# A change to a kernel

A Trainium2 kernel in Tile. Each change is traced through the code before it is run; then its result is given, and at the end why.

## The inputs

The reference program's inputs, by name, type and shape:

~~~text
x: float32 [4, 512, 512]
ctx_1024: float32 [4, 512, 256]
L0_xattn_Wq: float32 [128, 256]
L0_xattn_bq: float32 [128]
L0_xattn_Wk: float32 [128, 256]
L0_xattn_bk: float32 [128]
L0_ffn_ln1_w: float32 [512]
L0_ffn_ln2_w: float32 [512]
L0_ffn_wq: float32 [512, 2048]
L0_ffn_wk: float32 [512, 2048]
L0_ffn_wv: float32 [512, 2048]
L0_ffn_wo: float32 [2048, 512]
L0_ffn_gate_w: float32 [16, 512]
L0_ffn_eg_w: float32 [16, 352, 512]
L0_ffn_eu_w: float32 [16, 352, 512]
L0_ffn_ed_w: float32 [16, 512, 352]
L0_ffn_sg_w: float32 [704, 512]
L0_ffn_su_w: float32 [704, 512]
L0_ffn_sd_w: float32 [512, 704]
~~~

## The kernel

This version passes the check below.

~~~python
import math
from contextlib import ExitStack
import concourse.bass as bass
import concourse.tile as tile
from concourse import mybir
from concourse.masks import make_identity
from concourse._compat import with_exitstack
F16 = mybir.dt.float16
F32 = mybir.dt.float32
I32 = mybir.dt.int32
U32 = mybir.dt.uint32
AF = mybir.ActivationFunctionType
ALU = mybir.AluOpType
AX = mybir.AxisListType
P = 128
B, S, D = 4, 512, 512
T = B * S
C = D // P
NT = S // P
CC = 256 // P
H, HD = 16, 128
G = 8
HG = H // G
GW = HG * HD
E, K, I = 16, 6, 352
SI = 704
G2 = 2 * I
IP = 3 * P
SR = SI - 5 * P
SCAP = 6
XN = 8
ON = 61
LB = T // P
NS = E * SCAP
XB = XN * P + 1
YX = XB + NS * P
WS = 256.0
HS = 16.0
VS = 64.0
PS = 4096.0
GS = 8.0
LAG = 1
MLAG = 2
PSC = 1.0 / (HS * WS)
@with_exitstack
def xattn_moe_block_kernel(ctx: ExitStack, tc: tile.TileContext, x, ctxT, wqkx, bqk, ln1, ln2,
                           wqk, wv, wo, gate, ew0, ew1, ed, sgu, sd, out, stop=None):
    nc = tc.nc
    const = ctx.enter_context(tc.tile_pool(name="const", bufs=1))
    hpool = ctx.enter_context(tc.tile_pool(name="hpool", bufs=4))
    dram = ctx.enter_context(tc.tile_pool(name="dram", bufs=1, space=bass.MemoryType.DRAM))
    psum = ctx.enter_context(tc.tile_pool(name="psum", bufs=1, space=bass.MemoryType.PSUM))
    NB = dict(a=2, s=4, w=2)
    def bank(tag, name):
        return psum.tile([P, 512], F32, tag=tag, name=name, bufs=NB[tag])
    def split(hi, lo, src, scale):
        nc.scalar.activation(hi, src, AF.Copy, scale=scale)
        nc.vector.scalar_tensor_tensor(lo, src, scale, hi, ALU.mult, ALU.subtract)
    def split1(hi, lo, src):
        nc.scalar.activation(hi, src, AF.Copy)
        nc.vector.tensor_tensor(lo, src, hi, ALU.subtract)
    def mm3(o, terms, start=True, stop=True):
        n = len(terms)
        for j, (lh, ll, rh, rl) in enumerate(terms):
            nc.tensor.matmul(o, lh, rh, start=start and j == 0, stop=False)
            nc.tensor.matmul(o, lh, rl, start=False, stop=False)
            nc.tensor.matmul(o, ll, rh, start=False, stop=stop and j == n - 1)
    def flip(o, i):
        return nc.sync.dma_start_transpose(out=o, in_=i)
    def after(ins, first):
        tc.add_manual_dep(ins.ins, first.ins.name,
                          mybir.DependencyInfo(mybir.DependencyClass.NoSync, mybir.DependencyReason.DATA),
                          reason="order on the queue")
    mhalf = const.tile([P, NT], F32, name="mhalf")
    nc.vector.memset(mhalf, -0.5)
    def rsqrt(o, v, eps):
        n = o.shape[1]
        nc.vector.tensor_scalar(o, v, eps, None, ALU.add)
        nc.gpsimd.tensor_tensor(o, o, mhalf[:, :n], ALU.pow)
    ident = const.tile([P, P], F32, name="ident")
    make_identity(nc, ident)
    big16 = const.tile([P, P], F16, name="big16")
    nc.vector.tensor_scalar(big16, ident, 32768.0, None, ALU.mult)
    tri = const.tile([P, P], F32, name="tri")
    neg16 = const.tile([P, P], F16, name="neg16")
    nc.gpsimd.memset(tri, 1.0)
    nc.gpsimd.affine_select(out=tri, in_=tri, pattern=[[1, P]], compare_op=ALU.is_gt, fill=0.0,
                            base=0, channel_multiplier=-1)
    nc.vector.tensor_scalar(neg16, tri, -60000.0, None, ALU.mult)
    su = const.tile([P, P], F16, name="su")
    nc.vector.tensor_copy(su, tri)
    onesm = const.tile([P, P], F16, name="onesm")
    nc.vector.memset(onesm, 1.0)
    ones16 = const.tile([1, S], F16, name="ones16")
    nc.vector.memset(ones16, 16.0)
    ln2b = const.tile([P, D], F32, name="ln2b")
    nc.sync.dma_start(ln2b, ln2.partition_broadcast(P))
    nc.vector.tensor_scalar(ln2b, ln2b, HS, None, ALU.mult)
    ioi = const.tile([P, E], I32, name="ioi")
    nc.gpsimd.iota(ioi, pattern=[[1, E]], base=0, channel_multiplier=0)
    ioe = const.tile([P, E], F32, name="ioe")
    nc.vector.tensor_copy(ioe, ioi)
    kp1 = const.tile([P, K], F32, name="kp1")
    nc.vector.tensor_scalar(kp1, ioe[:, :K], 1.0, None, ALU.add)
    ebase = const.tile([P, E], F32, name="ebase")
    nc.vector.tensor_scalar(ebase, ioe, float(T), None, ALU.mult)
    tokid = const.tile([P, B * NT], I32, name="tokid")
    nc.gpsimd.iota(tokid, pattern=[[P, B * NT]], base=0, channel_multiplier=1)
    iop = const.tile([P, 1], F32, name="iop")
    nc.vector.tensor_copy(iop, tokid[:, 0:1])
    hid_d = [dram.tile([P, NT, D], F32, name=f"hid_d{b}") for b in range(B)]
    x1_d = [dram.tile([P, NT, D], F32, name=f"x1_d{b}") for b in range(B)]
    wqk_d = [dram.tile([P, 2048], F16, name=f"wqk_d{h}") for h in range(H)]
    wv_d = [dram.tile([P, 8 * GW], F16, name=f"wv_d{g}") for g in range(G)]
    wo_d = [dram.tile([P, 2 * HG * D], F16, name=f"wo_d{g}") for g in range(G)]
    h2_d = dram.tile([T + 1, 2 * D], F16, name="h2_d")
    r_d = [dram.tile([P, NT, D], F32, name=f"r_d{b}") for b in range(B)]
    l_d = dram.tile([(E * LB + 1) * P, 1], I32, name="l_d")
    y_d = dram.tile([YX + (ON - XN) * P, D], F32, name="y_d")
    dumi = const.tile([P, E * LB + 1], I32, name="dumi")
    nc.vector.memset(dumi, T)
    nc.gpsimd.dma_start(l_d.rearrange("(p n) o -> p (n o)", p=P), dumi)
    zrow = const.tile([1, 2 * D], F16, name="zrow")
    nc.vector.memset(zrow, 0.0)
    nc.gpsimd.dma_start(h2_d[T:T + 1, :], zrow)
    nc.gpsimd.dma_start(y_d[XN * P:XB, :], zrow.bitcast(F32))
    g32 = const.tile([P, C * E], F32, name="g32")
    nc.sync.dma_start(g32, gate)
    gtp = const.tile([P, 2, C, E], F16, name="gtp")
    gtf = gtp.rearrange("p a c e -> p a (c e)")
    split(gtf[:, 0], gtf[:, 1], g32, WS)
    cw = const.tile([P, B * NT, K], F32, name="cw")
    tid = const.tile([P, B * NT, K], F32, name="tid")
    slot = const.tile([P, B * NT, K], F32, name="slot")
    slotu = const.tile([P, B * NT, K], U32, name="slotu")
    macc = const.tile([P, E], F16, name="macc0")
    nc.vector.memset(macc, 0.0)
    scat = []
    hT = [None] * B
    h2T = [None] * B
    rp = ctx.enter_context(tc.tile_pool(name="rp", bufs=1))
    bctx = ctx.enter_context(ExitStack())
    def bpool(name, bufs=2):
        return bctx.enter_context(tc.tile_pool(name=name, bufs=bufs, reuse_waits="tile"))
    actx = ctx.enter_context(ExitStack())
    ap_ = actx.enter_context(tc.tile_pool(name="ap", bufs=1, side="right", reuse_waits="tile"))
    at_ = actx.enter_context(tc.tile_pool(name="at", bufs=2, side="right", reuse_waits="tile"))
    asm = actx.enter_context(tc.tile_pool(name="asm", bufs=4, side="right", reuse_waits="tile"))
    stg = bpool("stg")
    wp = bpool("wp")
    wg = bpool("wg")
    hq = bpool("hq")
    vp = bpool("vp")
    he = bpool("he")
    ht = bpool("ht")
    bsm = bpool("bsm", 5)
    xp = bpool("xp")
    x2p = bpool("x2p", 1)
    ln1b = ap_.tile([P, D], F32, name="ln1b")
    nc.sync.dma_start(ln1b, ln1.partition_broadcast(P))
    nc.vector.tensor_scalar(ln1b, ln1b, HS, None, ALU.mult)
    wx32 = at_.tile([P, 2 * CC * P], F32, tag="f32", name="wx32")
    nc.sync.dma_start(wx32, wqkx.rearrange("p a c d -> p (a c d)"))
    wxp = ap_.tile([P, 2, 2 * CC * P], F16, name="wxp")
    split(wxp[:, 0], wxp[:, 1], wx32, WS)
    bx32 = at_.tile([1, 2 * P], F32, tag="f32", name="bx32")
    nc.sync.dma_start(bx32, bqk)
    bxp = ap_.tile([1, 2, 2 * P], F16, name="bxp")
    split(bxp[:, 0], bxp[:, 1], bx32, WS)
    def norm(src, scale, eps):
        st = asm.tile([P, 6], F32, name="st")
        nc.vector.bn_stats(st, src)
        mv = asm.tile([P, 2], F32, name="mv")
        nc.vector.bn_aggr(mv, st)
        rs = asm.tile([P, 1], F32, name="rs")
        rsqrt(rs, mv[:, 1:2], eps)
        if scale != 1.0:
            nc.vector.tensor_scalar(rs, rs, scale, None, ALU.mult)
        nb = asm.tile([P, 1], F32, name="nb")
        nc.vector.scalar_tensor_tensor(nb, mv[:, 0:1], -1.0, rs, ALU.mult, ALU.mult)
        return rs, nb
    def xattn(b):
        ct32 = ap_.tile([P, CC, S], F32, name="ct32")
        nc.sync.dma_start(ct32, ctxT[b])
        xt = ap_.tile([P, NT, D], F32, name="xt")
        nc.sync.dma_start(xt, x[b].rearrange("(t p) d -> p t d", p=P))
        ctp = ap_.tile([P, 2, CC, S], F16, name="ctp")
        split(ctp[:, 0], ctp[:, 1], ct32, HS)
        qk = []
        for a in range(2):
            ps = bank("a", f"xq{b}_{a}")
            w0 = [a * CC * P + c * P for c in range(CC)]
            mm3(ps, [(wxp[:, 0, w0[c]:w0[c] + P], wxp[:, 1, w0[c]:w0[c] + P],
                      ctp[:, 0, c, :], ctp[:, 1, c, :]) for c in range(CC)], stop=False)
            nc.tensor.matmul(ps, bxp[:, 0, a * P:(a + 1) * P], ones16, start=False, stop=False)
            nc.tensor.matmul(ps, bxp[:, 1, a * P:(a + 1) * P], ones16, start=False, stop=True)
            t = ap_.tile([P, 2, S], F16, name=f"xqk{a}")
            split(t[:, 0], t[:, 1], ps, PSC)
            qk.append(t)
        n = [0]
        def tmp(nm, dt):
            n[0] += 1
            f = dt is F32
            if b == 0 and n[0] // 2 % 2:
                return he.tile([P, S] if f else [P, NT, 2, P], dt, tag="pe3" if f else "pn3", name=nm)
            return at_.tile([P, S] if f else [P, NT, 2, P], dt, tag="f32" if f else "f16", name=nm)
        def pair(t):
            f = t.rearrange("p k a q -> p (k a q)")
            return f, f[:, :S], f[:, S:]
        yield
        lnp = ap_.tile([P, 2 * C, S], F16, name="lnp")
        ptp = ap_.tile([P, 2 * C, S], F16, name="ptp")
        for m in range(NT):
            ml = slice(m * P, (m + 1) * P)
            ps = bank("s", f"en{b}_{m}")
            mm3(ps, [(qk[0][:, 0, ml], qk[0][:, 1, ml], qk[1][:, 0], qk[1][:, 1])])
            nm = asm.tile([P, 1], F32, name="nm")
            nc.vector.tensor_reduce(nm, ps, AX.X, ALU.max, negate=True)
            pm = tmp("pm", F32)
            sm = asm.tile([P, 1], F32, name="sm")
            nc.scalar.activation(pm, ps, AF.Exp, bias=nm, accum_out=sm)
            rc = asm.tile([P, 1], F32, name="rc")
            nc.vector.reciprocal(rc, sm)
            nc.vector.tensor_scalar(rc, rc, PS, None, ALU.mult)
            pn, hi, lo = pair(tmp("pn", F16))
            split(hi, lo, pm, rc)
            flip(ptp[:, :, ml], pn)
            yield
            rs, nb = norm(xt[:, m, :], WS, 1e-5)
            lx = tmp("lx", F32)
            nc.gpsimd.tensor_scalar(lx, xt[:, m, :], rs, nb, ALU.mult, ALU.add)
            lh, hi, lo = pair(tmp("lh", F16))
            split1(hi, lo, lx)
            flip(lnp[:, :, ml], lh)
            yield
        hT[b] = hpool.tile([P, 2 * C, S], F16, tag="hT", name=f"hT{b}")
        for t in range(NT):
            ps = bank("w", f"xm{b}_{t}")
            tl = slice(t * P, (t + 1) * P)
            xv = xt[:, t, :]
            mm3(ps, [(lnp[:, c, tl], lnp[:, C + c, tl], ptp[:, c], ptp[:, C + c]) for c in range(C)])
            nc.vector.scalar_tensor_tensor(xv, ps, 1.0 / (WS * PS), xv, ALU.mult, ALU.add)
            nc.sync.dma_start(x1_d[b][:, t, :], xv)
            rs, nb = norm(xv, 1.0, 1e-5)
            yield
            hd = tmp("hd", F32)
            nc.gpsimd.tensor_scalar(hd, xv, rs, nb, ALU.mult, ALU.add)
            hh, hi, lo = pair(tmp("hh", F16))
            ms = asm.tile([P, 1], F32, name="ms")
            nc.scalar.activation(hi, hd, AF.Square, scale=1.0 / math.sqrt(D), accum_out=ms)
            nc.sync.dma_start(hid_d[b][:, t, :], hd)
            if stop == "A":
                nc.sync.dma_start(out[b, tl], hd)
            r3 = asm.tile([P, 1], F32, name="r3")
            rsqrt(r3, ms, 1e-6)
            yield
            hn = tmp("hn", F32)
            nc.vector.scalar_tensor_tensor(hn, hd, r3, ln1b, ALU.mult, ALU.mult)
            split1(hi, lo, hn)
            flip(hT[b][:, :, tl], hh)
            yield
    if stop == "A":
        for b in range(B):
            for _ in xattn(b):
                pass
        return
    for _ in xattn(0):
        pass
    shx = {}
    def shared_pool():
        actx.close()
        sp = ctx.enter_context(tc.tile_pool(name="sp", bufs=1, side="right", reuse_waits="tile"))
        shw = shx["w"] = sp.tile([P, 2, C * 2 * SI], F16, name="shw")
        sdw = shx["d"] = sp.tile([P, 2, 6 * D], F16, name="sdw")
        for j in range(0, C * 2 * SI, 1024):
            pieces.append((shw[:, :, j:min(j + 1024, C * 2 * SI)], sgu[:, j:min(j + 1024, C * 2 * SI)]))
        for j in range(0, 6 * D, 1024):
            pieces.append((sdw[:, :, j:j + 1024], sd[:, j:j + 1024]))
    def fetch(b, pool, tag, n, src, scr, nm):
        w = pool.tile([P, 2, n], F16, tag=tag, name=f"{nm}_{b}")
        if b > 0:
            nc.gpsimd.dma_start(w.rearrange("p a n -> p (a n)"), scr)
            return w
        st_ = stg.tile([P, 1024], F32, tag="st", name=f"{nm}_st")
        nc.sync.dma_start(st_[:, :n], src)
        split(w[:, 0], w[:, 1], st_[:, :n], WS)
        nc.gpsimd.dma_start(scr, w.rearrange("p a n -> p (a n)"))
        return w
    pieces = []
    def shared_weights():
        if pieces:
            dst, src = pieces.pop(0)
            st_ = stg.tile([P, 1024], F32, tag="st", name="shst")
            n = src.shape[1]
            nc.gpsimd.dma_start(st_[:, :n], src)
            split(dst[:, 0], dst[:, 1], st_[:, :n], WS)
    def scatter(n):
        while scat and n:
            tt, k = scat.pop(0)
            ins = nc.gpsimd.indirect_dma_start(
                out=l_d, out_offset=bass.IndirectOffsetOnAxis(ap=slotu[:, tt, k:k + 1], axis=0),
                in_=tokid[:, tt:tt + 1], in_offset=None)
            tc.declare_no_dep(ins.ins, group="scat", reason="the slots differ")
            tc.add_to_no_dep_group("scat", ins.ins)
            scats.append(ins)
            n -= 1
    scats = []
    zz = {}
    def route1(b, x2):
        ms = bsm.tile([P, NT], F32, name="rms")
        for t in range(NT):
            sq = xp.tile([P, D], F16, name="rsq", bufs=1)
            nc.scalar.activation(sq, x2[:, t, :], AF.Square, scale=1.0 / math.sqrt(D),
                                 accum_out=ms[:, t:t + 1])
        rr = bsm.tile([P, NT], F32, name="rrs")
        rsqrt(rr, ms, 1e-6)
        h2T[b] = hpool.tile([P, 2 * C, S], F16, tag="hT", name=f"h2T{b}")
        for t in range(NT):
            tt = b * NT + t
            tl = slice(t * P, (t + 1) * P)
            h2 = xp.tile([P, D], F32, name="h2", bufs=1)
            nc.vector.scalar_tensor_tensor(h2, x2[:, t, :], rr[:, t:t + 1], ln2b, ALU.mult, ALU.mult)
            h2p = xp.tile([P, 2 * D], F16, name="h2p")
            split1(h2p[:, :D], h2p[:, D:], h2)
            nc.sync.dma_start(h2_d[tt * P:(tt + 1) * P, :], h2p)
            zz["flip"] = flip(h2T[b][:, :, tl], h2p)
            x1t = xp.tile([P, D], F32, name="x1t", bufs=1)
            nc.sync.dma_start(x1t, x1_d[b][:, t, :])
            nc.gpsimd.tensor_tensor(x1t, x1t, x2[:, t, :], ALU.add)
            nc.sync.dma_start(r_d[b][:, t, :], x1t)
    def route2(b):
        lg = bank("w", f"lg{b}")
        for t in range(NT):
            tl = slice(t * P, (t + 1) * P)
            n = 0
            for c in range(C):
                for a in range(2):
                    for e in range(2):
                        nc.tensor.matmul(lg[:, t * E:(t + 1) * E], h2T[b][:, a * C + c, tl], gtp[:, e, c, :],
                                         start=n == 0, stop=n == 15)
                        n += 1
        bs = slice(b * NT, (b + 1) * NT)
        lgv = lg[:, :NT * E].rearrange("p (t e) -> p t e", e=E)
        mx = rp.tile([P, NT], F32, name="gmx", bufs=1)
        nc.vector.tensor_reduce(mx, lgv, AX.X, ALU.max)
        pr = rp.tile([P, NT, E], F32, name="gpr", bufs=1)
        nc.vector.tensor_tensor(pr, lgv, mx.unsqueeze(2).to_broadcast([P, NT, E]), ALU.subtract)
        nc.scalar.activation(pr, pr, AF.Exp, scale=PSC)
        sm = rp.tile([P, NT], F32, name="gsm", bufs=1)
        nc.vector.tensor_reduce(sm, pr, AX.X, ALU.add)
        rc = rp.tile([P, NT], F32, name="grc", bufs=1)
        nc.vector.reciprocal(rc, sm)
        nc.vector.tensor_tensor(pr, pr, rc.unsqueeze(2).to_broadcast([P, NT, E]), ALU.mult)
        v8 = rp.tile([P, NT, 8], F32, name="v8", bufs=1)
        i8 = rp.tile([P, NT, 8], U32, name="i8", bufs=1)
        for t in range(NT):
            nc.vector.max(v8[:, t, :], pr[:, t, :])
            nc.vector.max_index(i8[:, t, :], v8[:, t, :], pr[:, t, :])
        sv = rp.tile([P, NT], F32, name="gsv", bufs=1)
        nc.vector.tensor_reduce(sv, v8[:, :, :K], AX.X, ALU.add)
        rv = rp.tile([P, NT], F32, name="grv", bufs=1)
        nc.vector.reciprocal(rv, sv)
        ix = rp.tile([P, NT, K], F32, name="ix", bufs=1)
        nc.vector.tensor_copy(ix, i8[:, :, :K])
        oh = rp.tile([P, NT * K, E], F32, name="oh", bufs=1)
        nc.vector.tensor_tensor(
            oh, ix.rearrange("p t k -> p (t k)").unsqueeze(2).to_broadcast([P, NT * K, E]),
            ioe.unsqueeze(1).to_broadcast([P, NT * K, E]), ALU.is_equal)
        mf = rp.tile([P, NT, E], F32, name="mf", bufs=1)
        nc.vector.tensor_reduce(mf, oh.rearrange("p (t k) e -> p t e k", k=K), AX.X, ALU.add)
        mm = rp.tile([P, NT, E], F16, name="mm", bufs=1)
        nc.vector.tensor_copy(mm, mf)
        cs = mf
        for sft in (1, 2, 4, 8):
            nx = rp.tile([P, NT, E], F32, name="rcs", bufs=2)
            nc.vector.tensor_copy(nx[:, :, :sft], cs[:, :, :sft])
            nc.vector.tensor_tensor(nx[:, :, sft:], cs[:, :, sft:], cs[:, :, :E - sft], ALU.add)
            cs = nx
        nc.vector.tensor_tensor(cs, cs, mf, ALU.mult)
        nc.vector.tensor_tensor(pr, pr, rv.unsqueeze(2).to_broadcast([P, NT, E]), ALU.mult)
        zz[b] = oh, mm, cs, pr
    def route3(b):
        nonlocal macc
        oh, mm, cs, pr = zz[b]
        bs = slice(b * NT, (b + 1) * NT)
        rk = bank("w", f"rk{b}")
        for t in range(NT):
            o = rk[:, t * E:(t + 1) * E]
            nc.tensor.matmul(o, su, mm[:, t, :], start=True, stop=False)
            nc.tensor.matmul(o, onesm, macc, start=False, stop=True)
            m2 = const.tile([P, E], F16, name=f"macc{b}_{t}")
            nc.vector.tensor_tensor(m2, macc, mm[:, t, :], ALU.add)
            macc = m2
        rb = rp.tile([P, NT, E], F32, name="rb", bufs=1)
        nc.vector.tensor_tensor(rb, rk[:, :NT * E].rearrange("p (t e) -> p t e", e=E),
                                ebase.unsqueeze(1).to_broadcast([P, NT, E]), ALU.add)
        o4 = oh.rearrange("p (t k) e -> p t k e", k=K)
        w4 = rp.tile([P, NT * K, E], F32, name="w4", bufs=1)
        for t in range(NT):
            nc.vector.tensor_tensor(o4[:, t], cs[:, t, :].unsqueeze(1).to_broadcast([P, K, E]),
                                    kp1.unsqueeze(2).to_broadcast([P, K, E]), ALU.is_equal)
        for dst, val in ((slot, rb), (cw, pr)):
            for t in range(NT):
                nc.vector.tensor_tensor(w4[:, t * K:(t + 1) * K, :], o4[:, t],
                                        val[:, t, :].unsqueeze(1).to_broadcast([P, K, E]), ALU.mult)
            nc.vector.tensor_reduce(dst[:, bs, :].rearrange("p t k -> p (t k)"), w4, AX.X, ALU.add)
        nc.vector.tensor_tensor(w4, oh, ioe.unsqueeze(1).to_broadcast([P, NT * K, E]), ALU.mult)
        nc.vector.tensor_reduce(tid[:, bs, :].rearrange("p t k -> p (t k)"), w4, AX.X, ALU.add)
        nc.vector.tensor_copy(slotu[:, bs, :], slot[:, bs, :])
        for t in range(NT):
            for k in range(K):
                scat.append((b * NT + t, k))
    x2s, vts, aos, qks, pts = {}, {}, {}, {}, {}
    def values(b, g):
        hb = hT[b]
        wvt = fetch(b, wg, "wv", C * GW, wv[g], wv_d[g], f"wv{g}").rearrange("p a (c d) -> p a c d", c=C)
        vt = vts[b, g] = vp.tile([P, NT, 2, GW], F16, name="vt")
        for t in range(NT):
            tl = slice(t * P, (t + 1) * P)
            ps = bank("a", f"v{b}_{g}_{t}")[:, :GW]
            mm3(ps, [(hb[:, c, tl], hb[:, C + c, tl], wvt[:, 0, c], wvt[:, 1, c]) for c in range(C)])
            split(vt[:, t, 0], vt[:, t, 1], ps, VS * PSC)
    def queries(b, h):
        hb = hT[b]
        wt = fetch(b, wp, "wqk", 1024, wqk[h], wqk_d[h], f"wqk{h}").rearrange("p l (a c d) -> p l a c d", a=2, c=C)
        qk = qks[b, h] = []
        for a in range(2):
            ps = bank("a", f"qk{b}_{h}_{a}")
            mm3(ps, [(wt[:, 0, a, c], wt[:, 1, a, c], hb[:, c], hb[:, C + c]) for c in range(C)])
            t = hq.tile([P, 2, S], F16, tag=f"qk{a}", name=f"qkt{a}")
            split(t[:, 0], t[:, 1], ps, PSC * (4.0 / math.sqrt(HD) if a == 0 else 0.25))
            qk.append(t)
    def scores(b, h):
        qk = qks[b, h]
        pt = pts[b, h] = ht.tile([P, 2 * NT, S], F16, name="pt")
        for t in range(NT):
            w = (t + 1) * P
            tl = slice(t * P, w)
            ps = bank("s", f"sc{b}_{h}_{t}")
            nc.tensor.matmul(ps[:, :w], qk[0][:, 0, tl], qk[1][:, 0, :w], start=True, stop=False)
            nc.tensor.matmul(ps[:, :w], qk[0][:, 0, tl], qk[1][:, 1, :w], start=False, stop=False)
            nc.tensor.matmul(ps[:, :w], qk[0][:, 1, tl], qk[1][:, 0, :w], start=False, stop=False)
            nc.tensor.matmul(ps[:, tl], big16, neg16, start=False, stop=True)
            nm = bsm.tile([P, 1], F32, name="bnm")
            nc.vector.tensor_reduce(nm, ps[:, :w], AX.X, ALU.max, negate=True)
            pe = he.tile([P, w], F32, tag=f"pe{t}", name=f"pe{t}")
            sm = bsm.tile([P, 1], F32, name="bsum")
            nc.scalar.activation(pe, ps[:, :w], AF.Exp, bias=nm, accum_out=sm)
            rc = bsm.tile([P, 1], F32, name="brc")
            nc.vector.reciprocal(rc, sm)
            nc.vector.tensor_scalar(rc, rc, PS, None, ALU.mult)
            pn = he.tile([P, t + 1, 2, P], F16, tag=f"pn{t}", name=f"pn{t}")
            split(pn[:, :, 0], pn[:, :, 1], pe.rearrange("p (k q) -> p k q", q=P), rc)
            flip(pt[:, :2 * (t + 1), tl], pn.rearrange("p k a q -> p (k a q)"))
    def attend(b, h):
        g, hh = divmod(h, HG)
        vt, pt = vts[b, g], pts[b, h]
        if hh == 0:
            aos[b, g] = vp.tile([P, HG, 2, S], F16, name="ao")
        ao = aos[b, g]
        pv = bank("w", f"av{b}_{h}")
        hl = slice(hh * HD, (hh + 1) * HD)
        for k in range(NT):
            mm3(pv[:, k * P:], [(vt[:, k, 0, hl], vt[:, k, 1, hl], pt[:, 2 * k, k * P:],
                                 pt[:, 2 * k + 1, k * P:])], start=k == 0, stop=k == NT - 1)
        split(ao[:, hh, 0], ao[:, hh, 1], pv, 1.0 / PS)
    def project(b, g):
        if g == 0:
            x2s[b] = x2p.tile([P, NT, D], F32, name="x2")
            nc.gpsimd.dma_start(x2s[b], hid_d[b])
        ao, x2 = aos[b, g], x2s[b]
        wot = fetch(b, wg, "wo", HG * D, wo[g], wo_d[g], f"wo{g}").rearrange("p a (c d) -> p a c d", c=HG)
        for t in range(NT):
            tl = slice(t * P, (t + 1) * P)
            ps = bank("w", f"wo{b}_{g}_{t}")
            mm3(ps, [(ao[:, j, 0, tl], ao[:, j, 1, tl], wot[:, 0, j], wot[:, 1, j]) for j in range(HG)])
            nc.vector.scalar_tensor_tensor(x2[:, t, :], ps, 1.0 / (VS * WS), x2[:, t, :], ALU.mult, ALU.add)
    NH = B * H
    back = None
    for n in range(NH + LAG):
        if n < NH:
            b, h = divmod(n, H)
            if h == 0:
                back = xattn(b + 1) if b + 1 < B else None
                if b == B - 1:
                    shared_pool()
            queries(b, h)
            if h % HG == 0:
                values(b, h // HG)
        m = n - LAG
        if 0 <= m < NH:
            attend(*divmod(m, H))
        if n < NH:
            scores(*divmod(n, H))
        if 0 <= m < NH:
            b, h = divmod(m, H)
            if h % HG == HG - 1:
                project(b, h // HG)
            if h == H - 1:
                route1(b, x2s[b])
                if stop == "B":
                    nc.sync.dma_start(out[b].rearrange("(t p) d -> p t d", p=P), x2s[b])
        if m >= H:
            b, h = divmod(m - H, H)
            if h == 1:
                route2(b)
            elif h == 2:
                route3(b)
            scatter(2)
            shared_weights()
        if back is not None and n % H != H - 1:
            for _ in range(2):
                next(back, None)
        elif back is not None:
            for _ in back:
                pass
    if stop == "B":
        return
    bctx.close()
    st2 = ctx.enter_context(tc.tile_pool(name="st2", bufs=2, side="right", reuse_waits="tile"))
    accs = {}
    def residual(b):
        if b not in accs:
            pool = hpool if b else st2
            accs[b] = pool.tile([P, NT, D], F32, tag="hT", name=f"acc{b}", bufs=None if b else 1)
            nc.sync.dma_start(accs[b], r_d[b])
        return accs[b]
    shw, sdw = shx["w"], shx["d"]
    def shared(b, half):
        SH = S // 2
        cl = slice(half * SH, (half + 1) * SH)
        hs = st2.tile([P, 6, 2, SH], F16, name="hs")
        for ic in range(6):
            R = P if ic < 5 else SR
            def proj(ps, a):
                o0 = ic * 8 * P + a * C * P
                mm3(ps, [(shw[:, 0, o0 + c * P:o0 + (c + 1) * P], shw[:, 1, o0 + c * P:o0 + (c + 1) * P],
                          h2T[b][:, c, cl], h2T[b][:, C + c, cl]) for c in range(C)])
            sg = st2.tile([P, SH], F32, name="ssg")
            hf = st2.tile([P, SH], F32, name="shf")
            pg = bank("a", f"sg{b}_{half}_{ic}")[:, :SH]
            proj(pg, 0)
            nc.scalar.activation(sg[:R], pg[:R], AF.Silu, scale=PSC)
            if ic < 5:
                pu = bank("w", f"su{b}_{half}_{ic}")[:, :SH]
                proj(pu, 1)
                nc.vector.scalar_tensor_tensor(hf[:R], pu, GS * PSC, sg[:R], ALU.mult, ALU.mult)
            else:
                nc.vector.tensor_scalar(hf[:R], pg[R:2 * R], GS * PSC, None, ALU.mult)
                nc.vector.tensor_tensor(hf[:R], hf[:R], sg[:R], ALU.mult)
            split1(hs[:R, ic, 0], hs[:R, ic, 1], hf[:R])
        acc = residual(b)
        for t in range(half * NT // 2, (half + 1) * NT // 2):
            tl = slice(t * P - half * SH, (t + 1) * P - half * SH)
            ps = bank("s", f"sy{b}_{t}")
            mm3(ps, [(hs[:R_, ic, 0, tl], hs[:R_, ic, 1, tl],
                      sdw[:R_, 0, ic * D:(ic + 1) * D], sdw[:R_, 1, ic * D:(ic + 1) * D])
                     for ic in range(6) for R_ in ((P if ic < 5 else SR),)])
            nc.vector.scalar_tensor_tensor(acc[:, t], ps, 1.0 / (GS * WS), acc[:, t], ALU.mult, ALU.add)
    shared(0, 0)
    route2(B - 1)
    shared(0, 1)
    route3(B - 1)
    scatter(B * NT * K)
    for b in (1, 2):
        for half in range(2):
            shared(b, half)
    mw = ctx.enter_context(tc.tile_pool(name="mw", bufs=2, reuse_waits="tile"))
    mp = ctx.enter_context(tc.tile_pool(name="mp", bufs=2, reuse_waits="tile"))
    ms1 = ctx.enter_context(tc.tile_pool(name="ms1", bufs=1, reuse_waits="tile"))
    def part(dst, src):
        st_ = mw.tile([P, IP * 4], F32, tag="est", name="est", bufs=3)
        n = dst.shape[2]
        src(st_[:, :n])
        split(dst[:, 0], dst[:, 1], st_[:, :n], WS)
    NG = C * G2
    lrows = l_d.rearrange("(r n) o -> r (n o)", n=P)
    lt = ms1.tile([NS, P], I32, name="lt")
    for e in range(E):
        nc.sync.dma_start(lt[e * SCAP:(e + 1) * SCAP, :], lrows[e * LB:e * LB + SCAP, :])
    ids = ms1.tile([P, NS], U32, name="ids")
    def to_ids(dst, src, n, nm):
        f = ms1.tile([P, P], F32, name=nm)
        nc.vector.tensor_copy(f[:n], src)
        ps = bank("w", nm + "p")
        nc.tensor.transpose(ps[:, :n], f[:n], ident[:n, :n])
        nc.vector.tensor_copy(dst, ps[:, :n])
    to_ids(ids, lt, NS, "ltf")
    cps = bank("w", "cnt")
    nc.tensor.matmul(cps[:, :E], onesm, macc, start=True, stop=True)
    cnt = ms1.tile([P, E], F32, name="cnt")
    nc.vector.tensor_copy(cnt, cps[:, :E])
    NL = LB - SCAP
    thr = ms1.tile([P, NL], F32, name="thr")
    nc.vector.tensor_scalar(thr, ioe[:, SCAP:], float(P), None, ALU.mult)
    gt = ms1.tile([P, E, NL], F32, name="gt")
    nc.vector.tensor_tensor(gt, cnt.unsqueeze(2).to_broadcast([P, E, NL]),
                            thr.unsqueeze(1).to_broadcast([P, E, NL]), ALU.is_gt)
    mt = ms1.tile([P, E], F32, name="mt")
    nc.vector.tensor_reduce(mt, gt, AX.X, ALU.add)
    cs = mt
    for sft in (1, 2, 4, 8):
        nx = ms1.tile([P, E], F32, name=f"cs{sft}")
        nc.vector.tensor_copy(nx[:, :sft], cs[:, :sft])
        nc.vector.tensor_tensor(nx[:, sft:], cs[:, sft:], cs[:, :E - sft], ALU.add)
        cs = nx
    tot = ms1.tile([1, 1], I32, name="tot")
    nc.vector.tensor_copy(tot, cs[0:1, E - 1:E])
    fl = ms1.tile([P, E], F32, name="fl")
    nc.vector.tensor_scalar(fl, cs, iop, None, ALU.is_le)
    ex = ms1.tile([P, 1], F32, name="ex")
    nc.vector.tensor_reduce(ex, fl, AX.X, ALU.add)
    nc.vector.tensor_tensor(fl, fl, mt, ALU.mult)
    eb = ms1.tile([P, 1], F32, name="eb")
    nc.vector.tensor_reduce(eb, fl, AX.X, ALU.add)
    ri = ms1.tile([P, 1], F32, name="ri")
    nc.vector.scalar_tensor_tensor(ri, ex, float(LB), iop, ALU.mult, ALU.add)
    nc.vector.tensor_tensor(ri, ri, eb, ALU.subtract)
    nc.vector.tensor_scalar(ri, ri, float(SCAP), float(E * LB), ALU.add, ALU.min)
    riu = ms1.tile([P, 1], U32, name="riu")
    nc.vector.tensor_copy(riu, ri)
    lo_ = ms1.tile([P, P], I32, name="lo_")
    nc.gpsimd.indirect_dma_start(out=lo_, out_offset=None, in_=lrows,
                                 in_offset=bass.IndirectOffsetOnAxis(ap=riu, axis=0))
    oids = ms1.tile([P, P], U32, name="oids")
    to_ids(oids, lo_, P, "lof")
    nc.vector.tensor_scalar(ex, ex, float(E - 1), None, ALU.min)
    dg = ms1.tile([P, P], F16, name="dg")
    nc.vector.tensor_scalar(dg, ident, ex, None, ALU.mult)
    wps = bank("w", "wix")
    nc.tensor.matmul(wps[:, :P], onesm, dg, start=True, stop=True)
    wxf = ms1.tile([P, P], F32, name="wxf")
    nc.vector.tensor_scalar(wxf, wps[:, :P], float(P), iop, ALU.mult, ALU.add)
    wix = ms1.tile([P, P], U32, name="wix")
    nc.vector.tensor_copy(wix, wxf)
    adj = ms1.tile([P, E], F32, name="adj")
    nc.vector.tensor_tensor(adj, cs, mt, ALU.subtract)
    nc.vector.tensor_scalar(adj, adj, float(P), -float(SCAP * P), ALU.mult, ALU.add)
    yru = ms1.tile([P, B * NT, K], U32, name="yru")
    yrc = ms1.tile([P, B * NT, K], U32, name="yrc")
    for b in range(B):
        sha = [P, NT * K, E]
        sl = slice(b * NT, (b + 1) * NT)
        tf = tid[:, sl].rearrange("p t k -> p (t k)")
        oha = ms1.tile(sha, F32, name="oha")
        nc.vector.tensor_tensor(oha, tf.unsqueeze(2).to_broadcast(sha), ioe.unsqueeze(1).to_broadcast(sha),
                                ALU.is_equal)
        nc.vector.tensor_tensor(oha, oha, adj.unsqueeze(1).to_broadcast(sha), ALU.mult)
        bx = ms1.tile([P, NT * K], F32, name="bx")
        nc.vector.tensor_reduce(bx, oha, AX.X, ALU.add)
        rk = ms1.tile([P, NT * K], F32, name="rkk")
        nc.vector.scalar_tensor_tensor(rk, tf, -float(T), slot[:, sl].rearrange("p t k -> p (t k)"),
                                       ALU.mult, ALU.add)
        ge = ms1.tile([P, NT * K], F32, name="ge")
        nc.vector.tensor_scalar(ge, rk, float(SCAP * P), None, ALU.is_ge)
        nc.vector.tensor_tensor(bx, bx, rk, ALU.add)
        yr = ms1.tile([P, NT * K], F32, name="yr")
        nc.vector.scalar_tensor_tensor(yr, tf, float(SCAP * P), rk, ALU.mult, ALU.add)
        nc.vector.tensor_scalar(yr, yr, float(XB), None, ALU.add)
        dv = ms1.tile([P, NT * K], F32, name="dv")
        nc.vector.scalar_tensor_tensor(dv, bx, float(XN * P), yr, ALU.min, ALU.subtract)
        nc.vector.tensor_tensor(dv, dv, ge, ALU.mult)
        nc.vector.tensor_tensor(dv, dv, yr, ALU.add)
        nc.vector.tensor_copy(yrc[:, sl].rearrange("p t k -> p (t k)"), dv)
        nc.vector.scalar_tensor_tensor(ge, bx, float(XN * P), ge, ALU.is_ge, ALU.mult)
        nc.vector.tensor_scalar(bx, bx, float(YX - 2 * XN * P), None, ALU.add)
        nc.vector.tensor_tensor(bx, bx, ge, ALU.mult)
        nc.vector.tensor_scalar(bx, bx, float(XN * P), None, ALU.add)
        nc.vector.tensor_copy(yru[:, sl].rearrange("p t k -> p (t k)"), bx)
    hns = []
    for j in range(3):
        t = ms1.tile([P, 2, IP], F16, name=f"hn{j}")
        nc.vector.memset(t, 0.0)
        hns.append(t)
    RI = (P, P, I - 2 * P)
    pend = []
    count = [0]
    def item(wt, dt, idx, row):
        n = count[0]
        count[0] += 1
        xg = mp.tile([P, 2 * D], F16, name="xg", bufs=4)
        nc.gpsimd.indirect_dma_start(out=xg, out_offset=None, in_=h2_d,
                                     in_offset=bass.IndirectOffsetOnAxis(ap=idx, axis=0))
        xT = mp.tile([P, 2 * C, P], F16, name="xT", bufs=3)
        flip(xT, xg)
        pg = bank("a", f"g{n}")[:, :I]
        pu = bank("w", f"u{n}")[:, :I]
        for c in range(C):
            for o, o0 in ((pg, c * G2), (pu, c * G2 + I)):
                nc.tensor.matmul(o, xT[:, c], wt[:, 0, o0:o0 + I], start=c == 0, stop=False)
                nc.tensor.matmul(o, xT[:, c], wt[:, 1, o0:o0 + I], start=False, stop=False)
            for o, o0 in ((pg, c * G2), (pu, c * G2 + I)):
                nc.tensor.matmul(o, xT[:, C + c], wt[:, 0, o0:o0 + I], start=False, stop=c == C - 1)
        sg = mp.tile([P, I], F32, name="sg")
        nc.scalar.activation(sg, pg, AF.Silu, scale=PSC)
        hf = mp.tile([P, I], F32, name="hf")
        nc.vector.scalar_tensor_tensor(hf, pu, GS * PSC, sg, ALU.mult, ALU.mult)
        hn = hns[n % 3]
        split1(hn[:, 0, :I], hn[:, 1, :I], hf)
        hhT = mp.tile([P, 6, P], F16, name="hhT", bufs=3)
        flip(hhT, hn.rearrange("p a d -> p (a d)"))
        pend.append((n, hhT, dt, row))
        down(MLAG)
    def down(keep):
        while len(pend) > keep:
            n, hhT, dt, row = pend.pop(0)
            ps = bank("s", f"y{n}")
            mm3(ps, [(hhT[:R, ic], hhT[:R, 3 + ic], dt[:R, 0, ic * D:(ic + 1) * D], dt[:R, 1, ic * D:(ic + 1) * D])
                     for ic, R in enumerate(RI)])
            yt = mp.tile([P, D], F32, name="yt")
            nc.scalar.activation(yt, ps, AF.Copy, scale=1.0 / (GS * WS))
            nc.sync.dma_start(y_d[row:row + P, :], yt)
    def weights(load):
        wt = mw.tile([P, 2, NG], F16, name="wt")
        dt = mw.tile([P, 2, 3 * D], F16, name="dt")
        for j in range(2):
            part(wt[:, :, j * G2 * 2:(j + 1) * G2 * 2], lambda o, j=j: load(o, (ew0, ew1)[j]))
        part(dt, lambda o: load(o, ed))
        return wt, dt
    def static_weights(e):
        def load(dst, src):
            ins = nc.sync.dma_start(dst, src[e * P:(e + 1) * P, :])
            if e == 0:
                after(ins, zz["flip"])
        return weights(load)
    def extra_weights(o):
        def load(dst, src):
            nc.gpsimd.indirect_dma_start(out=dst, out_offset=None, in_=src,
                                         in_offset=bass.IndirectOffsetOnAxis(ap=wix[:, o:o + 1], axis=0))
        return weights(load)
    def extra(o, wd, row):
        item(*wd, oids[:, o:o + 1], row)
    def combine(k, idx, rows, tts=range(B * NT)):
        for tt in tts:
            acc = residual(tt // NT)[:, tt % NT]
            yg = mp.tile([P, D], F32, name="yg", bufs=3)
            nc.gpsimd.indirect_dma_start(out=yg, out_offset=None, in_=y_d[:rows, :],
                                         in_offset=bass.IndirectOffsetOnAxis(ap=idx[:, tt, k:k + 1], axis=0))
            nc.vector.scalar_tensor_tensor(acc, yg, cw[:, tt, k:k + 1], acc, ALU.mult, ALU.add)
            if k == K - 1:
                nc.sync.dma_start(out[tt // NT, (tt % NT) * P:(tt % NT + 1) * P, :], acc)
    work = []
    for e in range(E):
        work.append((e, None))
        if e * XN // (E - K) != (e + 1) * XN // (E - K) and e < E - K:
            work.append((None, e * XN // (E - K)))
    load = lambda e, o: static_weights(e) if o is None else extra_weights(o)
    nxt = load(*work[0])
    for i, (e, o) in enumerate(work):
        wd = nxt
        for j in range(SCAP if o is None else 1):
            if o is None:
                n = e * SCAP + j
                item(*wd, ids[:, n:n + 1], XB + n * P)
            else:
                extra(o, wd, o * P)
            if j == 0 and i + 1 < len(work):
                nxt = load(*work[i + 1])
            if o is None and e > E - K and j >= MLAG:
                combine(e - (E - K) - 1, yrc, XB + e * SCAP * P, range(4 * (j - MLAG), 4 * (j - MLAG) + 4))
    down(0)
    shared(3, 0)
    shared(3, 1)
    combine(K - 1, yrc, YX)
    if stop is None or stop == "all":
        rv = nc.values_load(tot[0:1, 0:1], min_val=0, max_val=E * NL)
        with tc.If(rv > XN):
            for o in range(XN, ON):
                extra(o, extra_weights(o), YX + (o - XN) * P)
            down(0)
            for k in range(K):
                combine(k, yru, YX + (ON - XN) * P)
def _pc(a, n):
    return a.reshape(n, 128, -1).transpose(1, 0, 2)
def host_layout(i):
    import numpy as np
    f = {k: np.asarray(v) for k, v in i.items()}
    g = lambda n: f["L0_ffn_" + n]
    r = {}
    r["x"] = f["x"]
    r["ctxT"] = f["ctx_1024"].transpose(0, 2, 1).reshape(B, CC, P, S).transpose(0, 2, 1, 3)
    r["wqkx"] = np.stack([_pc(f["L0_xattn_Wq"].T, CC), _pc(f["L0_xattn_Wk"].T, CC)], 1)
    r["bqk"] = np.concatenate([f["L0_xattn_bq"], f["L0_xattn_bk"]])[None, :]
    r["ln1"] = g("ln1_w")
    r["ln2"] = g("ln2_w")
    r["wqk"] = np.stack([g(n).reshape(C, P, H, HD).transpose(2, 1, 0, 3) for n in ("wq", "wk")], 2)
    r["wv"] = g("wv").reshape(C, P, G, GW).transpose(2, 1, 0, 3)
    r["wo"] = g("wo").reshape(G, HG, P, D).transpose(0, 2, 1, 3)
    for n in ("wqk", "wv", "wo"):
        r[n] = r[n].reshape(r[n].shape[0], P, -1)
    r["gate"] = _pc(g("gate_w").T, C).reshape(P, C * E)
    egu = np.concatenate([g("eg_w"), g("eu_w")], 1).transpose(0, 2, 1)
    r["ew0"], r["ew1"] = egu.reshape(E, 2, 2, P, G2).transpose(1, 0, 3, 2, 4).reshape(2, E * P, 2 * G2)
    ed = np.pad(g("ed_w").transpose(0, 2, 1), ((0, 0), (0, IP - I), (0, 0)))
    r["ed"] = ed.reshape(E, 3, P, D).transpose(0, 2, 1, 3).reshape(E * P, 3 * D)
    sg, su = (_pc(g(n).T, C) for n in ("sg_w", "su_w"))
    cols = [w[:, :, j * P:(j + 1) * P].reshape(P, C * P) for j in range(5) for w in (sg, su)]
    cols.append(np.concatenate([sg[:, :, 5 * P:], su[:, :, 5 * P:]], 2).reshape(P, C * P))
    r["sgu"] = np.concatenate(cols, 1)
    r["sd"] = _pc(np.pad(g("sd_w").T, ((0, 6 * P - SI), (0, 0))), 6).reshape(P, 6 * D)
    return {k: np.ascontiguousarray(v) for k, v in r.items()}
_OUTS = [((B, S, D), "float32")]
def kernel(**inputs):
    import numpy as _np
    import concourse.bacc as _bacc
    import concourse.tile as _tile
    from concourse import mybir as _mybir
    from concourse.bass_utils import run_bass_kernel_spmd as _run
    nc = _bacc.Bacc("TRN2", target_bir_lowering=False, num_devices=1)
    arrays, args = {}, []
    for name, a in host_layout(inputs).items():
        arrays[f"in_{name}_dram"] = a
        args.append(nc.dram_tensor(f"in_{name}_dram", a.shape, _mybir.dt.from_np(a.dtype), kind="ExternalInput").ap())
    for i, (shape, dtype) in enumerate(_OUTS):
        dt = _mybir.dt.from_np(_np.dtype(dtype))
        args.append(nc.dram_tensor(f"out_{i}_dram", shape, dt, kind="ExternalOutput").ap())
    with _tile.TileContext(nc, schedule_with_timeline_sim=True) as tc:
        xattn_moe_block_kernel(tc, *args)
    r = _run(nc, [arrays], core_ids=[0])
    return r.results[0]["out_0_dram"]
~~~

## The check

Each version is built for the chip and then run in the instruction-level simulator with its race detector on. The run must end, and the outputs must be finite and agree with the reference within bounds. A version can fail by a data race, a semaphore race, a deadlock, NaN or inf, wrong values, a read of memory that it has not written, or a refusal by the build. The simulator fills memory that was never written with NaN and refuses most reads of bytes that still belong to an earlier tile. Tile gives a tile its slot at its first write; tiles of one tag take their slots in the order in which the code first writes them, while other ready work may be reordered; a deadlock over slots is found when the kernel is built. The race detector takes semaphore waits and drains, with what follows from them, as order. Queue order serves between TensorE's matmuls and transposes, except in the row-tile case below; on another engine it does not order a compute instruction's write after an earlier compute instruction's read, whatever the distance. It also counts as data races, when nothing orders them, two engines on one PSUM bank and 32-partition quadrant, reads included; two matmuls from different row tiles of one tiling mode into one bank and quadrant; and two Pool instructions in which different Q7 cores both read or both write the same 16 partitions, the cores being counted from each operand's start partition. A wait on an engine's compute instruction covers its earlier compute instructions. Most reads of SBUF or PSUM bytes last written under another tensor's name are refused, padding included.

## Change 1, to the kernel above

~~~diff
--- before.py
+++ after.py
@@ -159,11 +159,11 @@
     ln1b = ap_.tile([P, D], F32, name="ln1b")
     nc.sync.dma_start(ln1b, ln1.partition_broadcast(P))
     nc.vector.tensor_scalar(ln1b, ln1b, HS, None, ALU.mult)
-    wx32 = at_.tile([P, 2 * CC * P], F32, tag="f32", name="wx32")
+    wx32 = at_.tile([P, 2 * CC * P], F32, tag="f", name="wx32")
     nc.sync.dma_start(wx32, wqkx.rearrange("p a c d -> p (a c d)"))
     wxp = ap_.tile([P, 2, 2 * CC * P], F16, name="wxp")
     split(wxp[:, 0], wxp[:, 1], wx32, WS)
-    bx32 = at_.tile([1, 2 * P], F32, tag="f32", name="bx32")
+    bx32 = at_.tile([1, 2 * P], F32, tag="f", name="bx32")
     nc.sync.dma_start(bx32, bqk)
     bxp = ap_.tile([1, 2, 2 * P], F16, name="bxp")
     split(bxp[:, 0], bxp[:, 1], bx32, WS)
@@ -180,9 +180,9 @@
         nc.vector.scalar_tensor_tensor(nb, mv[:, 0:1], -1.0, rs, ALU.mult, ALU.mult)
         return rs, nb
     def xattn(b):
-        ct32 = ap_.tile([P, CC, S], F32, name="ct32")
+        ct32 = stg.tile([P, 1024], F32, tag="st", name="ct32").rearrange("p (c s) -> p c s", c=CC)
         nc.sync.dma_start(ct32, ctxT[b])
-        xt = ap_.tile([P, NT, D], F32, name="xt")
+        xt = (ap_ if b else x2p).tile([P, NT, D], F32, tag="xt" if b else "x2", name=f"xt{b}")
         nc.sync.dma_start(xt, x[b].rearrange("(t p) d -> p t d", p=P))
         ctp = ap_.tile([P, 2, CC, S], F16, name="ctp")
         split(ctp[:, 0], ctp[:, 1], ct32, HS)
@@ -194,22 +194,25 @@
                       ctp[:, 0, c, :], ctp[:, 1, c, :]) for c in range(CC)], stop=False)
             nc.tensor.matmul(ps, bxp[:, 0, a * P:(a + 1) * P], ones16, start=False, stop=False)
             nc.tensor.matmul(ps, bxp[:, 1, a * P:(a + 1) * P], ones16, start=False, stop=True)
-            t = ap_.tile([P, 2, S], F16, name=f"xqk{a}")
+            t = ap_.tile([P, 2, S], F16, name=f"xqk{a}", bufs=2)
             split(t[:, 0], t[:, 1], ps, PSC)
             qk.append(t)
-        n = [0]
+        n = dict(f=0, h=0)
         def tmp(nm, dt):
-            n[0] += 1
-            f = dt is F32
-            if b == 0 and n[0] // 2 % 2:
-                return he.tile([P, S] if f else [P, NT, 2, P], dt, tag="pe3" if f else "pn3", name=nm)
-            return at_.tile([P, S] if f else [P, NT, 2, P], dt, tag="f32" if f else "f16", name=nm)
+            k = "f" if dt is F32 else "h"
+            n[k] += 1
+            if b == 0:
+                pool, tag = ((he, "pe3"), (xp, "h2" if n[k] % 4 else "x1t"))[n[k] % 2 == 0] if k == "f" else \
+                    ((he, "pn3"), (xp, "h2p"))[n[k] % 2]
+            else:
+                pool, tag = at_, k
+            return pool.tile([P, S] if k == "f" else [P, 2 * S], dt, tag=tag, name=nm,
+                             bufs=1 if tag in ("h2", "x1t") else None)
         def pair(t):
-            f = t.rearrange("p k a q -> p (k a q)")
-            return f, f[:, :S], f[:, S:]
+            return t, t[:, :S], t[:, S:]
         yield
-        lnp = ap_.tile([P, 2 * C, S], F16, name="lnp")
-        ptp = ap_.tile([P, 2 * C, S], F16, name="ptp")
+        lnp, ptp = ((ap_ if b else ht).tile([P, 2 * C, S], F16, tag=nm if b else "pt", name=f"{nm}{b}")
+                    for nm in ("lnp", "ptp"))
         for m in range(NT):
             ml = slice(m * P, (m + 1) * P)
             ps = bank("s", f"en{b}_{m}")
@@ -264,8 +267,16 @@
             for _ in xattn(b):
                 pass
         return
-    for _ in xattn(0):
-        pass
+    bg = [xattn(b) for b in range(B)]
+    def step(b, n=1):
+        for _ in range(n):
+            next(bg[b], None)
+    step(0)
+    step(1)
+    step(0, 2 * NT)
+    for _ in range(2 * NT):
+        step(0)
+        step(1)
     shx = {}
     def shared_pool():
         actx.close()
@@ -318,13 +329,13 @@
         for t in range(NT):
             tt = b * NT + t
             tl = slice(t * P, (t + 1) * P)
-            h2 = xp.tile([P, D], F32, name="h2", bufs=1)
+            h2 = xp.tile([P, D], F32, tag="h2", name="h2", bufs=1)
             nc.vector.scalar_tensor_tensor(h2, x2[:, t, :], rr[:, t:t + 1], ln2b, ALU.mult, ALU.mult)
-            h2p = xp.tile([P, 2 * D], F16, name="h2p")
+            h2p = xp.tile([P, 2 * D], F16, tag="h2p", name="h2p")
             split1(h2p[:, :D], h2p[:, D:], h2)
             nc.sync.dma_start(h2_d[tt * P:(tt + 1) * P, :], h2p)
             zz["flip"] = flip(h2T[b][:, :, tl], h2p)
-            x1t = xp.tile([P, D], F32, name="x1t", bufs=1)
+            x1t = xp.tile([P, D], F32, tag="x1t", name="x1t", bufs=1)
             nc.sync.dma_start(x1t, x1_d[b][:, t, :])
             nc.gpsimd.tensor_tensor(x1t, x1t, x2[:, t, :], ALU.add)
             nc.sync.dma_start(r_d[b][:, t, :], x1t)
@@ -432,7 +443,7 @@
             qk.append(t)
     def scores(b, h):
         qk = qks[b, h]
-        pt = pts[b, h] = ht.tile([P, 2 * NT, S], F16, name="pt")
+        pt = pts[b, h] = ht.tile([P, 2 * NT, S], F16, tag="pt", name="pt")
         for t in range(NT):
             w = (t + 1) * P
             tl = slice(t * P, w)
@@ -449,9 +460,10 @@
             rc = bsm.tile([P, 1], F32, name="brc")
             nc.vector.reciprocal(rc, sm)
             nc.vector.tensor_scalar(rc, rc, PS, None, ALU.mult)
-            pn = he.tile([P, t + 1, 2, P], F16, tag=f"pn{t}", name=f"pn{t}")
-            split(pn[:, :, 0], pn[:, :, 1], pe.rearrange("p (k q) -> p k q", q=P), rc)
-            flip(pt[:, :2 * (t + 1), tl], pn.rearrange("p k a q -> p (k a q)"))
+            pn = he.tile([P, 2 * w], F16, tag=f"pn{t}", name=f"pn{t}")
+            pv = pn.rearrange("p (k a q) -> p k a q", a=2, q=P)
+            split(pv[:, :, 0], pv[:, :, 1], pe.rearrange("p (k q) -> p k q", q=P), rc)
+            flip(pt[:, :2 * (t + 1), tl], pn)
     def attend(b, h):
         g, hh = divmod(h, HG)
         vt, pt = vts[b, g], pts[b, h]
@@ -466,7 +478,7 @@
         split(ao[:, hh, 0], ao[:, hh, 1], pv, 1.0 / PS)
     def project(b, g):
         if g == 0:
-            x2s[b] = x2p.tile([P, NT, D], F32, name="x2")
+            x2s[b] = x2p.tile([P, NT, D], F32, tag="x2", name="x2")
             nc.gpsimd.dma_start(x2s[b], hid_d[b])
         ao, x2 = aos[b, g], x2s[b]
         wot = fetch(b, wg, "wo", HG * D, wo[g], wo_d[g], f"wo{g}").rearrange("p a (c d) -> p a c d", c=HG)
@@ -476,12 +488,12 @@
             mm3(ps, [(ao[:, j, 0, tl], ao[:, j, 1, tl], wot[:, 0, j], wot[:, 1, j]) for j in range(HG)])
             nc.vector.scalar_tensor_tensor(x2[:, t, :], ps, 1.0 / (VS * WS), x2[:, t, :], ALU.mult, ALU.add)
     NH = B * H
-    back = None
     for n in range(NH + LAG):
         if n < NH:
             b, h = divmod(n, H)
             if h == 0:
-                back = xattn(b + 1) if b + 1 < B else None
+                for j in range(1, b + 1):
+                    step(j, 99)
                 if b == B - 1:
                     shared_pool()
             queries(b, h)
@@ -508,12 +520,9 @@
                 route3(b)
             scatter(2)
             shared_weights()
-        if back is not None and n % H != H - 1:
-            for _ in range(2):
-                next(back, None)
-        elif back is not None:
-            for _ in back:
-                pass
+        if n < NH:
+            b, h = divmod(n, H)
+            step(min(b + 1, B - 1), 2 if b == 0 else 1 + (h < 2))
     if stop == "B":
         return
     bctx.close()
~~~

### Trace

1. The hunks, in order.
 - `wx32`, `bx32`: tag "f32" becomes "f" in `at_`.
 - `ct32` moves to `stg` tag "st" (2 slots), viewed as [P, 2, 512]. `xt` for batch 0 moves to `x2p` tag "x2" (1 slot); other batches keep `ap_`, tag "xt".
 - `xqk{a}` gets 2 buffers. `tmp` counts f and h separately and draws batch 0's scratch from `he` pe3/pn3 and `xp` h2/x1t/h2p. `lnp`/`ptp` of batch 0 go to `ht` tag "pt".
 - The loop that ran `xattn(0)` to exhaustion becomes `bg`, `step` and counted steps.
 - `route1`, `scores` and `project` get explicit tags; `pn` becomes flat, with a local view `pv`.
 - `back` is removed; `step(j, 99)` runs at each batch start and `step(min(b + 1, B - 1), ...)` at each head.

2. Tag "f" in `at_`. `wx32` is [128, 512] F32 and `bx32` is [1, 256]; the two slots hold both, and `tmp` of batches 1 to 3 follows with [128, 512]. At most `hd` and `hn` are live together there. Each is released by readers traced within the same generator, so the two slots turn over.

3. `ct32` in `stg`. CC is 2, so 1024 F32 columns view exactly as [P, 2, 512], and `split` takes [P, 2, 512] against `ctp[:, 0]`. Batches 0 and 1 take the two slots; the first `wqk0_st` needs batch 0's slot, released by its own `split`, which is traced earlier. No cycle.

4. `xt0` in `x2p`. Its last traced users precede the main loop, and `x2` is first written in `project(0, 0)`. The single slot is free in time as far as batch 0's generator is traced, which makes the extent of that tracing worth counting (step 7).

5. `tmp` for batch 0. f: 1 gives pe3, 2 gives "h2", 3 pe3, 4 "x1t". h: odd gives "h2p", even gives pn3. Shapes [128, 512] F32 and [128, 1024] F16 match the `scores` and `route1` tiles of those tags. `hd` at f = 9 is pe3 and `hn` at f = 10 is "h2", so the live pair sits in different pools. `pair` now slices [P, 1024] directly: `t[:, :S]` and `t[:, S:]` are the same bytes as before. `pv` in `scores` is rearranged "(k a q)", with k = t + 1, a = 2, q = 128: 2w columns, matching the flip. These hold.

6. `lnp`/`ptp` of batch 0 use the two "pt" slots; `ptp` is first written by the first flip, `lnp` by the second. `pt` of `scores(0, 0)` waits on their last matmul readers, traced earlier in the generator. No deadlock appears. `ctp` has one buffer: batch 0's readers are traced in `step(0)`, batch 1's writer in `step(1)`, so Tile has the dependency in the right direction.

7. How far does batch 0 run before `queries(0, 0)`? Count the yields in `xattn`. One stands before `lnp, ptp`: number 1. The m loop has two per trip, after `flip(ptp[:, :, ml], pn)` and after `flip(lnp[:, :, ml], lh)`: numbers 2 to 9. The t loop has three per trip: after `norm(xv, ...)`, after `rsqrt(r3, ms, 1e-6)`, and after `flip(hT[b][:, :, tl], hh)`: numbers 10 to 21.
 - `step(0)` reaches yield 1.
 - `step(0, 2 * NT)` is 8 more: yield 9, all four m trips done.
 - `for _ in range(2 * NT)` is 8 more: yield 17.
 Trip t = 0 covers 10, 11, 12; t = 1 covers 13, 14, 15; t = 2 covers 16, 17, 18. Yield 17 is in t = 2, after `rsqrt(r3, ...)` and before `hn`. So the flips into `hT[0]` have been issued for t = 0 and t = 1 only: columns 0 to 255.

8. Does a later line finish `bg[0]`? In the main loop `for j in range(1, b + 1)` starts at 1 and is empty for b = 0. `step(min(b + 1, B - 1), ...)` names 1, 2 or 3, with b from 0. `stop == "A"` returns earlier and is not taken. No line names generator 0 again. The old `for _ in xattn(0): pass` had run all 21 yields and the tail; nothing replaces its last four steps.

9. Consequence at n = 0. `queries(0, 0)` does `mm3(ps, [... hb[:, c], hb[:, C + c]) ...])`, with `hb = hT[0]`, all 512 columns. Columns 256 to 511 were never written. `hpool` was opened early with four slots and this is the first tile in it, so the bytes are unwritten rather than left by another tile. `values(0, 0)` likewise reads `hb[:, c, tl]` for t = 2 and 3.
 A second one: `project(0, 0)` loads `hid_d[0]` whole, while `nc.sync.dma_start(hid_d[b][:, t, :], hd)` ran for t = 0, 1, 2 only; the t = 3 rows of that DRAM tile are unwritten. `x1_d[0][:, 3, :]` is also read by `route1(0, ...)` without a writer.
 The matmul would take the NaN fill, so scores, softmax and outputs of batch 0 would be non-finite as well.

10. Other batches, briefly. Batch 1 has 1 + 8 steps, then 32 more at b = 0: complete. Batches 2 and 3 get 18 steps each, then `step(j, 99)` at the batch start completes them before `queries(b, 0)` and before `actx.close()`. `xt` with one buffer in `ap_` is used in sequence, since generator 2 starts only after `step(1, 99)`. `xqk` with two buffers covers the overlap of batches 0 and 1. `asm` with four buffers serves two generators, each holding `rs`/`nb` across one yield.

11. Weighing. No slot cycle, illegal operand or race was found in the printed lines; the pool growth is not summed, since most moved buffers reuse existing tags. The unfinished generator 0 is certain on every schedule, and is met at the first query matmul of batch 0: half of `hT[0]` is read without ever having been written. NaN (E) is the same fault seen downstream and is the nearest alternative. The forecast is a read of memory never written.

Verdict before the run: it reads memory that it has not written, or goes out of bounds (chance of passing: 3 in 100).

### Result

The version read memory that it had not written, or went out of bounds.

~~~text
RuntimeError: Attempt to read data for sbuf tensor hT0_413 (id: 91) accessed memory that's partially uninitialized
~~~

## Trying a fix

Steps 7 and 8 found it: `hT0_413` is `hT[0]`, partially uninitialized because `bg[0]` stops at yield 17 of 21. A repair has to trace batch 0's last four yields before `queries(0, 0)`; finishing it after the counted loop keeps the interleaving and mends `hid_d[0]` and `x1_d[0]` too.

~~~diff
--- before.py
+++ after.py
@@ -278,4 +278,5 @@
         step(0)
         step(1)
+    step(0, 99)
     shx = {}
     def shared_pool():
~~~

`step(0, 99)` runs the rest of trip t = 2 and all of t = 3, so every column of `hT[0]` and every row block of `hid_d[0]` and `x1_d[0]` has a writer before its readers. No tile tag or buffer is added, so space is unchanged. The remaining risk is a fault in the later batches or the shared `x2`, `pt` and scratch slots that the early stop hid; their traced order shows no cycle. Chance of passing: 88 in 100.

The patched version passed the check.

The run confirms that finishing generator 0 before the main loop suffices; the patched version was not run on a chip. It is a cure, supplying the missing writers. It gives up no counted interleaving: the last four yields of batch 0 are traced with no batch 1 step between them. `step(0, 3 * NT)` in place of `step(0, 2 * NT)` would also reach yield 21 by count; that was not run.

## Why change 1 failed

The deciding rule, stated with the check, is that memory must be written before it is read. Before the change, `for _ in xattn(0): pass` protected these lines by exhausting the generator ahead of `queries(0, 0)`. A chip would be harmed, by the code: no issued instruction produces the missing data, so stale bytes would enter every head of batch 0. That is not run.

The trace in hindsight. The forecast was right, by the right cause. Step 7 decided it; its counts recount correctly, and step 8 closed off any later resumption.

Step 10 is loose: "each holding `rs`/`nb` across one yield" is true of each generator's t loop, but in the overlap batch 1 is in its m loop, where `lx` uses `rs, nb` before the next yield. There only batch 0's t loop carries them over one, and it carries `r3` over another.

Step 9's NaN path was conditional; the run stopped at the refused read. Its further unwritten data, t = 3 of `hid_d[0]` and `x1_d[0]`, has the same cause, and the patched version writes it. Step 11 left the space unsummed; the build did get through.

To carry over. When a generator run to exhaustion is replaced by counted steps, count the steps it receives before each consumer of what it writes, and check that they carry it past every write that the consumer needs. A line that resumes it only after that consumer comes too late; yields beyond the last needed write may still be left for later.
